# A change to a kernel

A Trainium2 kernel in raw Bass. Each change is traced through the code before it is run; then its result is given, and at the end why.

## The inputs

From the reference program:

~~~python
kernel_name = 'mk_conv_attn_hybrid_d2_conv_nchw128_r2_8d187c'
~~~

The reference program's inputs, by name, type and shape:

~~~text
x: float32 [4, 64, 32, 32]
L0_conv_gamma: float32 [64]
L0_conv_beta: float32 [64]
L0_conv_W_in: float32 [256, 64]
L0_conv_conv_w: float32 [128, 1, 4]
L0_conv_conv_b: float32 [128]
L0_conv_W_x: float32 [36, 128]
L0_conv_W_dt: float32 [128, 4]
L0_conv_b_dt: float32 [128]
L0_conv_A_log: float32 [128, 16]
L0_conv_D_skip: float32 [128]
L0_conv_W_out: float32 [64, 128]
L0_conv_W_p: float32 [64, 64]
L0_conv_b_p: float32 [64]
L0_conv_s1: float32 [1]
L0_conv_s2: float32 [1]
L1_attn_Wq: float32 [64, 64]
L1_attn_Wk: float32 [64, 64]
L1_attn_Wv: float32 [64, 64]
L1_ffn_ffn_w1: float32 [33, 19, 64, 256]
L1_ffn_ffn_b1: float32 [33, 19, 256]
L1_ffn_ffn_w2: float32 [33, 19, 256, 64]
L1_ffn_ffn_b2: float32 [33, 19, 64]
L1_ffn_wq: float32 [33, 19, 64, 64]
L1_ffn_wk: float32 [33, 19, 64, 64]
L1_ffn_wv: float32 [33, 19, 64, 64]
L1_ffn_wo: float32 [33, 19, 64, 64]
L1_ffn_attn_mask: bool [33, 19]
L1_ffn_ffn_mask: bool [33, 19]
~~~

## The kernel

This version passes the check below. Parts that the changes do not touch are left out, as marked.

~~~python
import concourse.bass as bass
from concourse import mybir
from contextlib import ExitStack
FP32 = mybir.dt.float32
BF16 = mybir.dt.bfloat16
I32 = mybir.dt.int32
U32 = mybir.dt.uint32
U8 = mybir.dt.uint8
ALU = mybir.AluOpType
ACT = mybir.ActivationFunctionType
AX = mybir.AxisListType
B, C, L = 4, 64, 1024
DI, NS, DR = 128, 16, 4
NSEQ = 2 * B
NSTEP, NOPS, HID = 33, 19, 256
XW = L + 4
HALF = 512
# ... lines 18 to 21 left out
IDN, PAIR, CEN, MEAN, CAUS, SELV, IOTA, PERM = 0, 128, 256, 384, 512, 640, 672, 744
CONSTW = PERM + C
MASKW = -(-NSTEP * NOPS // 4)
def atleast(eng, sem, value):
    if not isinstance(value, int) or value > 0:
        eng.wait_ge(sem, value)
# ... lines 28 to 30 left out
class Attention:
    GRP = T2C // 128
    def __init__(self, nc, ctx, w, causal, bufs=None):
        tag = "l1_" if causal else "ex_"
        def sb(name, shape):
            return ctx.enter_context(nc.sbuf_tensor(tag + name, shape, FP32))
        def ps(name, shape):
            return ctx.enter_context(nc.psum_tensor(tag + name, shape, FP32))
        def sem(name):
            return ctx.enter_context(nc.semaphore(tag + name))
# ... lines 41 to 58 left out
        for sem, count in counts:
            eng.sem_inc(sem, count)
    def prime_pe(self, pe):
        for sem, count in ((self.q_full, 4), (self.k_full, 4), (self.v_full, 4), (self.s_full, 2 * self.GRP),
                           (self.turned, 4 * self.GRP), (self.o_full, self.GRP)):
            pe.sem_inc(sem, count)
    def prime_act(self, act):
        for sem, count in ((self.q_out, 4), (self.v_act, 2), (self.p_done, 2 * self.GRP), (self.pts_act, 2 * self.GRP), (self.rb_out, self.GRP)):
            act.sem_inc(sem, count)
    def prime_dve(self, dve):
        for sem, count in ((self.k_out, 4), (self.v_dve, 2), (self.nm_done, 2 * self.GRP), (self.pts_dve, 2 * self.GRP),
                           (self.rc_done, self.GRP), (self.o_out, self.GRP)):
# ... lines 71 to 103 left out
    def pe_project_v(self, pe, k, src, wv, quads):
        nc = self.nc
        for m in quads:
            atleast(pe, (self.v_dve, self.v_act)[m % 2], 2 * k + m // 2)
            for j in range(4):
                g = 4 * m + j
                last = nc.tensor.matmul((self.ob, self.rb)[m % 2][:, j * 128:(j + 1) * 128],
# ... lines 111 to 132 left out
    def pe_scores(self, pe, k, g):
# ... lines 134 to 138 left out
        for a in range(0, plain, HALF):
            m = min(HALF, plain - a)
            for r in range(2):
                rows = slice(C * r, C * r + C)
                last = nc.tensor.matmul(self.s[r][:, o + a:o + a + m], self.qt[rows, g * 128:(g + 1) * 128],
# ... lines 144 to 152 left out
                nc.tensor.matmul(self.s[r][:, o + plain:o + n], self.w["less"][:, 0, :], self.w["less"][:, 1, :],
                                 start=False, stop=True, skip_group_check=True).then_inc(self.s_full, 1)
    def pe_turn(self, pe, k, g, r):
# ... lines 156 to 160 left out
        for h, (a, m) in enumerate(self.halves(g)):
# ... lines 162 to 170 left out
            for j in range(a, a + m, 128):
                last = nc.tensor.transpose(self.pt[:, o + j:o + j + 128], self.p[g % 2][r][:, j:j + 128],
                                           self.w["cst"][:, IDN:IDN + 128])
            last.then_inc(self.turned, 1)
    def pe_values(self, pe, k, g, early=None):
        nc, p, bank = self.nc, g // 8, (self.ob, self.rb)[g % 2]
# ... lines 177 to 187 left out
        done = self.evacs_done(k, g) + len(self.halves(g))
# ... lines 189 to 191 left out
        for j in range(n):
            for r in range(2):
                last = nc.tensor.matmul(bank[C * r:C * r + C, 0:128], self.vv[:, p * 8 + j, r, :],
# ... lines 195 to 263 left out
    def act_turned(self, act, k, g):
        o = self.turn_start(g, 1)
        for h, (a, m) in enumerate(self.halves(g)):
            act.wait_ge(self.turned, self.turns_done(k, g, 1) + h + 1)
            atleast(act, self.o_full, self.GRP * k + g - 1)
            self.nc.scalar.activation(self.pts[g % 2][1][:, a:a + m], self.pt[:, o + a:o + a + m], ACT.Copy).then_inc(self.pts_act, 1)
    def act_inverse(self, act, k, g):
        bank = (self.ob, self.rb)[g % 2]
        act.wait_ge(self.o_full, self.GRP * k + g + 1)
        atleast(act, self.o_out, self.GRP * k + g - 1)
        self.nc.scalar.activation(self.rs[:, g % 2, :], bank[:, 128:256], ACT.Copy).then_inc(self.rb_out, 1)
# ... lines 275 to 297 left out
def build_all(nc, w, inp, scr, out):
    ctx = ExitStack()
    with ctx:
        def sb(name, shape, dt=FP32):
            return ctx.enter_context(nc.sbuf_tensor(name, shape, dt))
        def ps(name, shape):
            return ctx.enter_context(nc.psum_tensor(name, shape, FP32))
        def sem(name):
            return ctx.enter_context(nc.semaphore(name))
        POOLED = (1, 4, 6, 8, 10, 12, 14)
        NP = len(POOLED)
        NHH, NHC, NCC, NDA, NDB, LAG = 4, 3, 4, 3, 2, 3
        LAST, UNITS, SKIP_AT, AHEAD = NSEQ - 1, NS * NSEQ, 8, 1
        u2_all = sb("u2_all", [DI, 2 * L])
        u2 = [u2_all[:, i * L:(i + 1) * L] for i in range(2)]
        gate_all = sb("gate_all", [DI, 2 * L])
        gate = [gate_all[:, i * L:(i + 1) * L] for i in range(2)]
        dt_all = sb("dt_all", [DI, 2 * L])
        dt = [dt_all[:, i * L:(i + 1) * L] for i in range(2)]
# ... lines 317 to 324 stand in the diff
        hc = [sb(f"hc_{i}", [DI, L]) for i in range(NHC)]
        cc = [sb(f"cc_{i}", [DI, L]) for i in range(NCC)]
        bb = [sb(f"bb_{i}", [DI, L]) for i in range(2 if NP else 0)]
        dbu = [sb(f"dbu_{i}", [DI, L]) for i in range(NDB if NP else 0)]
        ex, rl = sb("ex", [DI, L]), sb("rl", [DI, L])
        pb = [ps(f"pb_{i}", [DI, L]) for i in range(2)]
        px = [ps(f"px_{h}", [128, HALF]) for h in range(2)]
        py = ps("py", [DI, L])
        b_full, dbu_done, da_done, scan_done = sem("b_full"), sem("dbu_done"), sem("da_done"), sem("scan_done")
        pooled_done, hc_done, hc_used = sem("pooled_done"), sem("hc_done"), sem("hc_used")
# ... lines 335 to 342 stand in the diff
        scr_in = sem("scr_in")
        c_in = [sem(f"c_in{i}") for i in range(NCC)]
        bb_in = [sem(f"bb_in{i}") for i in range(2)]
        ident, xs = w["cst"][:, IDN:IDN + 128], w["xs"]
        def half(h):
            return slice(h * HALF, (h + 1) * HALF)
        def part(r):
            return slice(C * r, C * r + C)
        def pooled(u):
            return u % NS in POOLED
        def pool_count(u):
            return NP * (u // NS) + sum(1 for n in POOLED if n < u % NS)
        def own_count(u):
# ... lines 356 to 373 stand in the diff
            return full(2 * b + 3, ADD) + 1 if b < B - 1 else full_gate(LAST) + 1
        def freed(s):
            return 1 + 2 * (s - 1) + outs_before(s - 1) if s else 0
        def freed_out(b):
            return freed(2 * b + 3) + 2 if b < B - 1 else freed(NSEQ)
        cst = w["cst"]
# ... lines 380 to 387 left out
        sval = sb("sval", [2, 1])
        mixed_done, wp_out = sem("mixed_done"), sem("wp_out")
        a_in, bc0_full = sem("a_in"), [sem(f"bc0_full{h}") for h in range(2)]
        stats, mv = sb("stats", [128, 2, 2, 6]), sb("mv", [128, 2, 2])
        gm, gdev, grs = sb("gm", [128, 2]), sb("gdev", [128, 2]), sb("grs", [128, 2])
        z0, zn = [dbu[p] for p in range(2)], [hh[p] for p in range(2)]
        sq, sd = [dt[1], u2[1]], [dtu[1], yg[1]]
        aff = [[hc[0], hc[1]], [dt[1], dtu[1]]]
        dev_at = [[t[:, h * HALF:(h + 1) * HALF] for h in range(2)] for t in (pb[0], py)]
        var_at = [[px[h][:, :] for h in range(2)], [pb[0][:, h * HALF:(h + 1) * HALF] for h in range(2)]]
# ... lines 398 to 405 left out
        gsd_done, grs_done, z0_done, dev_done, sq_done, var_done = (
            sem("gsd_done"), sem("grs_done"), sem("z0_done"), sem("dev_done"), sem("sq_done"), sem("var_done"))
        sd_done, rs_done, zn_done, lo_set, hi_set, aff_done = (
            sem("sd_done"), sem("rs_done"), sem("zn_done"), sem("lo_set"), sem("hi_set"), sem("aff_done"))
        xs_in = [sem(f"xs_in{s}") for s in range(NSEQ)]
        late_turned, late_out, wpg_done, wp_full = sem("late_turned"), sem("late_out"), sem("wpg_done"), sem("wp_full")
        sel_done, small_done, skip_set = sem("sel_done"), sem("small_done"), sem("skip_set")
# ... lines 413 to 432 left out
        IN, MIX = 0, 1
# ... lines 434 to 478 left out
        def run(eng, attend, feed, select=None):
# ... lines 480 to 508 left out
        def store_chunk(eng, c, done):
            half_at = (c % 2) * HALF
            eng.dma_start(dst[c // 2, :, half_at:half_at + HALF], fin[c]).then_inc(done, 16)
# ... lines 512 to 514 left out
        block = ctx.enter_context(nc.Block())
        def pe_x(pe, s, h):
            atleast(pe, px_free[h], freed(s))
# ... lines 518 to 524 left out
            nc.tensor.matmul(px[h][:, :], w["wca"][:, s % 2, :], xs[:, at + 3:at + 3 + HALF], start=True, stop=False)
            nc.tensor.matmul(px[h][:, :], w["wcb"][:, s % 2, :], xs[:, at + 1:at + 1 + HALF], start=False, stop=True).then_inc(px_full[h], 1)
        def pe_bc(pe, s, h):
            pe.wait_ge(u_done, 2 * s + h + 1)
            if s:
# ... lines 530 to 547 stand in the diff
            if s:
                pe.wait_ge(px_free[h], freed(s) + 1)
            nc.tensor.matmul(px[h][:, :], w["wdt"][:, :], u2[s % 2][:, half(h)], start=True, stop=False,
                             skip_group_check=True).then_inc(px_full[h], 1)
        def pe_dt_add(pe, s, h):
            pe.wait_ge(ln_done, 2 * s + h + 1)
            nc.tensor.matmul(px[h][:, :], ident, ex[:, half(h)], start=False, stop=False, skip_group_check=True)
            nc.tensor.matmul(px[h][:, :], ident, rl[:, half(h)], start=False, stop=True,
                             skip_group_check=True).then_inc(px_full[h], 1)
        def pe_gate(pe, q, h):
            if q < LAST:
                pe.wait_ge(u_done, 2 * (q + 1) + h + 1)
            else:
                pe.wait_ge(px_free[h], freed(NSEQ))
            rows = part(h)
            for t in range(2):
                at = xs_at(q) + t * HALF + 3 + h
                last = nc.tensor.matmul(px[h][part(t), :], w["wg"][rows, q % 2, rows], xs[rows, at:at + HALF], start=True, stop=True)
            last.then_inc(px_full[h], 1)
        def pe_b(pe, u):
            if u >= UNITS or pooled(u):
# ... lines 569 to 578 stand in the diff
                return
            q, n = divmod(u, NS)
            pe.wait_ge(hc_done, u + 1)
            for r in range(2):
                if n == 0:
                    atleast(pe, y_free, 2 * (q - 1) + r + 1)
                for t in range(2):
                    last = nc.tensor.matmul(py[part(t), half(r)], ident[part(r), part(r)], hc[u % NHC][part(r), half(t)],
                                            start=(n == 0), stop=(n == NS - 1), skip_group_check=True)
                last.then_inc(hc_used, 1)
        def pe_skip(pe, q):
            for r in range(2):
                for t in range(2):
                    nc.tensor.matmul(py[part(t), half(r)], w["dskd"][part(r), part(r)], u2[q % 2][part(r), half(t)],
                                     start=False, stop=False, skip_group_check=True)
        def pe_out_early(pe, b):
            for h in range(2):
                pe.wait_ge(px_free[h], freed_out(b))
                if b == B - 1:
                    pe.wait_ge(g_done, 2 * LAST + h + 1)
            for s in range(2):
                for h in range(2):
                    at, rows = (s * B + b) * XW + 3 + h * HALF + h, slice(C * h, C * h + C)
                    to = part(b % 2)
                    nc.tensor.matmul(px[h][to, :], w["skip"][rows, s, to], xs[rows, at:at + HALF], start=(s == 0), stop=False, skip_group_check=True)
        def pe_out_late(pe, b):
            to = part(b % 2)
            for r in range(2):
                pe.wait_ge(y_free, 2 * (2 * b + 1) + r + 1)
                for s in range(2):
                    for t in range(2):
                        last = nc.tensor.matmul(px[t][to, :], w["wo"][part(t), part(r)], yg[s][part(t), half(r)],
                                                start=False, stop=(r == 1 and s == 1), skip_group_check=True)
                        if r == 1 and s == 1:
                            last.then_inc(px_full[t], 1)
# ... lines 614 to 620 left out
        WDT = len(early)
# ... lines 622 to 626 left out
        def pe_turn(pe, n):
# ... lines 628 to 640 left out
            src, rows, to, _ = turns[n]
# ... lines 642 to 666 left out
        def pe_mid_dev(pe, call, c):
# ... lines 668 to 673 left out
            src = w["xm2"] if call == IN else t1
# ... lines 675 to 692 left out
        def pe_v(pe, m):
            pe.wait_ge(zq_done, 2 * (m // 2) + 2)
            for j in range(4):
                g = 4 * m + j
                last = nc.tensor.matmul(v_at[m][:, j * 128:(j + 1) * 128], zq[:, g * 128:(g + 1) * 128], w["wv1"][:, :],
# ... lines 698 to 773 left out
        def pe_feed(pe, k, ka, e, n, b):
            pe.wait_ge(hid_loaded, HID_LOADS * k + HID_LOADS)
            pe_hidden(pe, k, ka, 0)
            for c in range(NCH):
# ... lines 778 to 787 left out
                for m, made in ((0, zh_act), (1, zh_dve)):
                    pe.wait_ge(made, 2 * (NCH * k + c) + 2)
                    for r in range(2):
                        last = nc.tensor.matmul(py[C * r:C * r + C, col(c % 2)], w2[:, m, :], zh[c % 2][r][m],
                                                start=(m == 0), stop=(m == 1), skip_group_check=True)
                last.then_inc(z2_full, 1)
# ... lines 794 to 797 left out
        def _(pe):
# ... lines 799 to 820 left out
                pe_bc(pe, 0, h)
            pe_late(pe)
            pe_wp(pe)
# ... lines 824 to 835 stand in the diff
                pe_b(pe, u + 1)
                pe_sum(pe, u - LAG)
                for h in range(2):
                    if q < LAST:
                        if n == 0:
# ... lines 841 to 853 stand in the diff
                    if q % 2 == 0 and q > 0:
                        if n == 13 and h == 0:
# ... lines 856 to 863 left out
            pe_first_pair(pe, NS)
# ... lines 865 to 934 left out
        def act_x(act, s, h):
            act.wait_ge(px_full[h], full(s, X))
            if s >= 2:
# ... lines 938 to 958 stand in the diff
            nc.scalar.activation(rl[:, half(h)], px[h][:, :], ACT.Relu, bias=w["bdt"][:, :]).then_inc(d_read, 1)
        def act_one(act, s, h):
            act.wait_ge(d_read, 2 * s + h + 1)
            nc.scalar.activation(ex[:, half(h)], ex[:, half(h)], ACT.Exp, scale=-1.0).then_inc(e_done, 1)
            act.wait_ge(e_done, 2 * s + h + 1)
            nc.scalar.activation(px[h][:, :], ex[:, half(h)], ACT.Identity, bias=w["mone"][:, :], scale=-1.0).then_inc(one_done, 1)
        def act_ln(act, s, h):
            act.wait_ge(lost_done, 2 * s + h + 1)
            nc.scalar.activation(px[h][:, :], px[h][:, :], ACT.Ln, scale=-1.0).then_inc(ln_done, 1)
        def act_dt_out(act, s, h):
            act.wait_ge(px_full[h], full(s, ADD))
            atleast(act, scan_done, NS * (s - 1))
# ... lines 971 to 973 left out
            nc.scalar.activation(dt[s % 2][:, half(h)], px[h][:, :], ACT.Copy).then_inc(dt_done, 1)
        def act_gate(act, q, h):
            act.wait_ge(px_full[h], full_gate(q))
            atleast(act, y_free, 2 * (q - 2) + h + 1)
            nc.scalar.activation(gate[q % 2][:, half(h)], px[h][:, :], ACT.Silu).then_inc(g_done, 1)
        def act_exp(act, u):
            if u >= UNITS:
                return
            q, n = divmod(u, NS)
            if n == 0:
# ... lines 984 to 990 stand in the diff
                k = own_count(u)
                if k >= NDA:
                    behind = next(v for v in range(u - NDA, -1, -1) if not pooled(v) and own_count(v) == k - NDA)
                    act.wait_ge(scan_done, behind + 1)
                to = da[k % NDA]
            nc.scalar.activation(to[:, :], dt[q % 2][:, :], ACT.Exp, scale=w["aneg"][:, n:n + 1]).then_inc(da_done, 1)
        def act_out(act, b, h):
            act.wait_ge(px_full[h], full_out(b))
            r, at = C * (b % 2), (b // 2) * L + h * HALF
            nc.scalar.activation(w["xm2"][r:r + C, at:at + HALF], px[h][r:r + C, :], ACT.Copy).then_inc(xm_done, 1)
            act.wait_ge(xm_done, 2 * b + h + 1)
            act.sem_inc(px_free[h], 1)
# ... lines 1003 to 1016 left out
        def act_q(act, c):
            act.wait_ge(at.q_full, c + 1)
            nc.scalar.activation(at.qt[:, col(c)], qk[c][0], ACT.Copy, scale=SCALE).then_inc(at.q_out, 1)
        def act_v(act, m):
            act.wait_ge(at.v_full, m + 1)
            nc.scalar.activation(at.values(m), v_at[m].rearrange("p (g c) -> p g c", c=C), ACT.Copy).then_inc(at.v_act, 1)
# ... lines 1023 to 1029 stand in the diff
                if n == 3:
                    act_mid_sq(act, IN, c)
                if n == 7:
# ... lines 1033 to 1043 left out
        def act_inverse(act, g):
            if g in (4, 6):
                act.wait_ge(at.o_full, g + 1)
            if g == 4:
                nc.scalar.activation(token[:, 128:129], px[0][:, 256:257], ACT.Square).then_inc(token_done, 1)
            if g == 6:
                nc.scalar.activation(token[:, 129:130], px[0][:, 257:258], ACT.Ln, bias=w["eps"][:, :]).then_inc(token_done, 1)
# ... lines 1051 to 1069 left out
        def act_feed(act, k, ka, e, n, b):
            for c in range(NCH):
                for r in range(2):
# ... lines 1073 to 1075 left out
                    nc.scalar.activation(zh[c % 2][r][0], bank(pb[r], 0), ACT.Relu, bias=b1[:, 0:1]).then_inc(zh_act, 1)
# ... lines 1077 to 1084 left out
        def _(act):
            act.dma_start(cst[:, :], inp["consts"]).then_inc(cst_in, 16)
# ... lines 1087 to 1091 left out
            for r in range(2):
                act.dma_start(nat[part(r), NO, :].rearrange("p (t d) -> p t d", t=2),
                              inp["W_out"][:, part(r)].unsqueeze(1).broadcast_to((C, 2, C))).then_inc(act_w_in, 16)
# ... lines 1095 to 1097 left out
            def square(p, h):
                act.wait_ge(dev_done, 2 * p + h + 1)
                nc.scalar.activation(sq[p][:, half(h)], dev_at[p][h], ACT.Square).then_inc(sq_done, 1)
            def log(p, h):
                act.wait_ge(var_done, 2 * p + h + 1)
                nc.scalar.activation(sd[p][:, half(h)], var_at[p][h], ACT.Ln, bias=w["eps"][:, :]).then_inc(sd_done, 1)
            def inverse(p, h):
                act.wait_ge(sd_done, 2 * p + h + 1)
                nc.scalar.activation(sd[p][:, half(h)], sd[p][:, half(h)], ACT.Exp, scale=-0.5).then_inc(rs_done, 1)
# ... lines 1107 to 1111 left out
            def raised(h):
# ... lines 1113 to 1116 left out
                nc.scalar.activation(xs[C:128, 4 + h * HALF:4 + (h + 1) * HALF], zn[0][0:C, half(h)], ACT.Identity,
# ... lines 1118 to 1128 left out
                square(1, h)
            act.wait_ge(a_in, 16)
            nc.scalar.activation(w["aneg"][:, :], a_log, ACT.Exp).then_inc(a_exp, 1)
# ... lines 1132 to 1138 stand in the diff
                log(1, h)
            act.preload_act_table_set("exp_and_others")
            for h in range(2):
# ... lines 1142 to 1146 left out
            for u in range(UNITS):
                q, n = divmod(u, NS)
# ... lines 1149 to 1151 left out
                    act_exp(act, u + 2)
                for h in range(2):
                    if q < LAST:
# ... lines 1155 to 1171 stand in the diff
                    if q % 2 == 0 and q > 0 and n == 15:
                        act_out(act, q // 2 - 1, h)
                if q == LAST:
# ... lines 1175 to 1234 left out
        def dve_lost(dve, s, h):
            dve.wait_ge(one_done, 2 * s + h + 1)
            nc.vector.scalar_tensor_tensor(ex[:, half(h)], px[h][:, :], 1.0, ex[:, half(h)],
                                           ALU.add, ALU.add).then_inc(lost_done, 1)
# ... lines 1239 to 1248 left out
        def dve_unit(dve, u):
# ... lines 1250 to 1255 left out
            else:
                k = own_count(u)
                dve.wait_ge(b_full, k + 1)
                nc.vector.tensor_tensor(pb[u % 2][:, :], pb[u % 2][:, :], dtu[q % 2][:, :], ALU.mult).then_inc(dbu_done, 1)
# ... lines 1260 to 1263 left out
            nc.vector.tensor_tensor_scan(hh[u % NHH][:, :], decay[:, :], drive[:, :], 0.0,
                                         ALU.mult, ALU.add).then_inc(scan_done, 1)
        def dve_y(dve, q):
            for h in range(2):
                dve.wait_ge(hc_used, 2 * NS * (q + 1) - 1 + h)
                if q >= 2 and h == 0:
                    for t in range(2):
                        dve.wait_ge(px_full[t], full_out(q // 2 - 1))
                nc.vector.tensor_tensor(yg[q % 2][:, half(h)], py[:, half(h)], gate[q % 2][:, half(h)], ALU.mult).then_inc(y_free, 1)
        def dve_turned(dve, n):
            to, by = (w["wdt"][:, :], 1.0) if n == WDT else turns[n][2:]
            dve.wait_ge(turned, n + 1)
            nc.vector.tensor_scalar(to, turn_at(n, to.shape), by, None, ALU.mult).then_inc(turn_out, 1)
# ... lines 1277 to 1282 left out
        def dve_group(dve, p):
# ... lines 1284 to 1288 left out
            nc.vector.scalar_tensor_tensor(gdev[:, here], gdev[:, here], gdev[:, here], pg[p][:, 1:2], ALU.mult, ALU.add).then_inc(gn_chain, 1)
        def dve_normed(dve, p, h):
# ... lines 1291 to 1293 left out
            nc.vector.tensor_scalar(z0[p][:, half(h)], w["xst"][:, at:at + HALF], gm[:, p:p + 1], grs[:, p:p + 1],
                                    ALU.subtract, ALU.mult).then_inc(z0_done, 1)
        def dve_zn(dve, p, h):
            dve.wait_ge(rs_done, 2 * p + h + 1)
            nc.vector.tensor_tensor(zn[p][:, half(h)], dev_at[p][h], sd[p][:, half(h)], ALU.mult).then_inc(zn_done, 1)
        def dve_lowered(dve, h):
            dve.wait_ge(zn_done, h + 1)
            if h == 0:
                dve.wait_ge(turn_out, 3)
# ... lines 1303 to 1311 stand in the diff
            if n == 0:
                dve.wait_ge(late_out, 1)
                nc.vector.tensor_scalar(wpg, wpT, w["gam"][:, :], None, ALU.mult).then_inc(wpg_done, 1)
        def dve_t1(dve, c):
            dve.wait_ge(ln_rs, nth(IN, c) + 1)
            dve.wait_ge(map_full, c + 1)
            nc.vector.tensor_tensor(mid[c], mid[c], sd_at(c), ALU.mult).then_inc(za_done, 1)
            dve.wait_ge(za_done, c + 1)
            nc.vector.scalar_tensor_tensor(t1[:, col(c)], mid[c], w["bp"][:, :], xst[:, col(c)], ALU.add, ALU.add).then_inc(t1_done, 1)
        def dve_zq(dve, c):
# ... lines 1322 to 1324 left out
            nc.vector.tensor_tensor(zq[:, col(c)], mid[c], sd_at(c), ALU.mult).then_inc(zq_done, 1)
# ... lines 1326 to 1337 left out
        def finish(dve, g):
            here, temp = slice(g * 128, g * 128 + 128), o[:, (g % 8) * 128:(g % 8) * 128 + 128]
            if g == 6:
# ... lines 1341 to 1343 left out
                nc.vector.tensor_tensor(token[:, 0:1], px[0][:, 256:257], token[:, 129:130], ALU.mult).then_inc(token_done, 1)
            if g == 8:
                dve.wait_ge(at.rb_out, g + 1)
                dve.wait_ge(row_full, 1)
                nc.vector.tensor_copy(row[:, 0:NOPS], px[0][0:1, 256:256 + NOPS]).then_inc(pick, 1)
# ... lines 1349 to 1351 left out
        def dve_h(dve, c):
            dve.wait_ge(ln_rs, LN3 + c + 1)
            nc.vector.tensor_tensor(hn[:, col(c)], last_dev[c], last_sd(c), ALU.mult).then_inc(h_att, 1)
# ... lines 1355 to 1399 left out
        def write_word(dve, j, b):
# ... lines 1401 to 1404 left out
            nc.vector.tensor_reduce(nxt, w["code"][0:1, bass.DynSlice(at_step, NSTEP, NOPS)], AX.X, ALU.min).then_inc(pick, 1)
# ... lines 1406 to 1414 left out
            dve.sem_inc(word_done, 1)
# ... lines 1416 to 1419 left out
        def _(dve):
# ... lines 1421 to 1424 left out
            for slot, lo, hi in ((NCA, 3, 2), (NCB, 1, 0)):
                for part, tap in ((0, lo), (1, hi)):
                    nc.vector.tensor_scalar(nat[:, slot, C * part:C * part + C], win[:, 0, :],
                                            conv_w[:, tap:tap + 1], None, ALU.mult).then_inc(scaled, 1)
# ... lines 1429 to 1448 left out
            nc.vector.tensor_tensor(w["bp"][:, :], w["vcol"][:, 0, 5:6], pb[0][:, 128:129], ALU.add).then_inc(wp_out, 1)
            dve.wait_ge(a_exp, 1)
            nc.vector.tensor_scalar(w["aneg"][:, :], w["aneg"][:, :], -1.0, None, ALU.mult).then_inc(small_done, 1)
# ... lines 1452 to 1463 stand in the diff
                q, n = divmod(u, NS)
                if n == LAG and q > 0:
                    dve_y(dve, q - 1)
# ... lines 1467 to 1475 stand in the diff
            for c in range(2):
                dve_k(dve, c)
# ... lines 1478 to 1555 left out
        def pool_codes(pool):
            n = NSTEP * NOPS
            for h in range(2):
                pool.wait_ge(px_full[h], full_out(B - 1))
            nc.gpsimd.memset(w["code"][:, n:], 1000.0).then_inc(code_chain, 1)
            pool.wait_ge(mask_in, 32)
            pool.wait_ge(y_free, 2 * NSEQ)
            nc.gpsimd.tensor_copy(flags[:, :, :], mask_words.bitcast(U8).rearrange("a (i b) -> a i b", i=2)[:, :, 0:n]).then_inc(code_chain, 1)
            pool.wait_ge(code_chain, 2)
            nc.gpsimd.tensor_scalar(flags[:, 1, :], flags[:, 1, :], 2.0, None, ALU.mult).then_inc(code_chain, 1)
# ... lines 1566 to 1568 left out
            nc.gpsimd.tensor_scalar(flags[:, 1, :], flags[:, 0, :], 0.0, 1000.0, ALU.is_equal, ALU.mult).then_inc(code_chain, 1)
# ... lines 1570 to 1572 left out
            nc.gpsimd.tensor_tensor(w["code"][:, 0:n].rearrange("a (b o) -> a b o", o=NOPS),
                                    flags[:, 0, :].rearrange("a (b o) -> a b o", o=NOPS),
                                    cst[0:1, IOTA:IOTA + NSTEP].unsqueeze(2).broadcast_to((1, NSTEP, NOPS)), ALU.add).then_inc(code_chain, 1)
        @block.gpsimd
        def _(pool):
# ... lines 1578 to 1592 left out
            for slot, lo, hi in ((0, 3, 2), (1, 1, 0)):
                for part, tap in ((0, lo), (1, hi)):
                    nc.gpsimd.tensor_scalar(nat2[:, slot, C * part:C * part + C].rearrange("p (y x) -> p y x", y=8), shuffled(win[:, 0, :]),
                                            conv_w[:, tap:tap + 1], None, ALU.mult).then_inc(mixed_done, 1)
# ... lines 1597 to 1599 left out
            nc.gpsimd.tensor_copy(nat2[0:6, 3, :].rearrange("p (r y x) -> p r y x", r=2, y=8),
                                  vecs.rearrange("p (r x y) -> p r y x", r=2, y=8)).then_inc(mixed_done, 1)
            pool.wait_ge(s_in, 32)
# ... lines 1603 to 1612 stand in the diff
                pool.wait_ge(zn_done, 2 * p + 2)
                nc.gpsimd.tensor_scalar(aff[p][kind][:, :], zn[p][:, :], w["vcol"][:, kind, 3:4], w["vcol"][:, kind, 4:5],
                                        ALU.mult, ALU.add).then_inc(aff_done, 1)
# ... lines 1616 to 1618 left out
            for k in range(2):
                rows = slice(C * k, C * k + C)
                for i, at in ((0, IDN + C * k), (1, PERM)):
                    for r in range(2):
                        nc.gpsimd.tensor_scalar(w["skip"][rows, i, C * r:C * r + C], cst[rows, at:at + C],
                                                w["scol"][rows, i:i + 1], None, ALU.mult).then_inc(skip_set, 1)
                pool.wait_ge(skip_set, 4 * k + 4)
            nc.gpsimd.tensor_scalar(w["dskd"][:, :], cst[:, IDN:IDN + 128], w["dsk"][:, :], None, ALU.mult).then_inc(sel_done, 1)
# ... lines 1627 to 1647 left out
        def sp_attend(sp, k, kf, e, n):
            settle(sp, wo_full, NCH * k, passed)
            for i, name in enumerate(("wq", "wk", "wv", "wo")):
                src = inp[name].rearrange("b o i j -> i (b o) j")[:, bass.ds(e, 1), :].rearrange("i a j -> i (a j)")
                for r in range(2):
                    s = slice(C * r, C * r + C)
                    sp.dma_start(wa[i][s, s], src).then_inc(att_loaded, 16)
        def sp_feed(sp, k, ka, e, n, b):
# ... lines 1656 to 1660 left out
            sp.dma_start(b1.unsqueeze(2), sb1, allow_slow_non_contiguous=True).then_inc(hid_loaded, 16)
            s2 = inp["ffn_w2"].rearrange("b o (m i) j -> i (b o) m j", m=2)[:, bass.ds(e, 1), :, :].rearrange("i a m j -> i (a m) j")
            sp.dma_start(w2, s2).then_inc(ffn_loaded, 16)
            sb2 = inp["ffn_b2"].rearrange("b o i -> i (b o)")[:, bass.ds(e, 1)]
# ... lines 1665 to 1681 stand in the diff
            if u >= UNITS or not pooled(u):
# ... lines 1683 to 1689 stand in the diff
        def _(sp):
            xd = inp["x"].rearrange("(p r) c h w -> p (r c) (h w)", r=2)
            for p in range(2):
# ... lines 1693 to 1698 left out
            for i, name in ((3, "gamma"), (4, "beta"), (5, "b_p")):
                sp.dma_start(vecs[i:i + 1, :].rearrange("a (r c) -> a r c", r=2),
                             inp[name].rearrange("(a r c) -> a r c", a=1, r=1).broadcast_to((1, 2, C))).then_inc(vec_in, 16)
# ... lines 1702 to 1714 left out
            for u in range(UNITS):
                q, n = divmod(u, NS)
                if u == 4:
                    for s in range(4, NSEQ):
# ... lines 1719 to 1726 left out
            for loaded, count in ((att_loaded, ATT_LOADS), (hid_loaded, HID_LOADS), (ffn_loaded, FFN_LOADS)):
                sp.sem_inc(loaded, count)
# ... lines 1729 to 1740 left out
def program(nc, inp, out):
    ctx = ExitStack()
    with ctx:
        shapes = {"cst": [128, CONSTW], "bp": [128, 1],
                  "eps": [128, 1], "mone": [128, 1], "wp": [128, 128], "wq1": [128, 128], "wk1": [128, 128], "wv1": [128, 128],
                  "xm2": [128, T2C], "xst": [128, T2C], "xs": [128, NSEQ * XW], "wts": [128, 12 * 128]}
        scan_only = {"vcol": [128, 2, 6], "scol": [128, 2], "aneg": [128, NS]}
        w = {name: ctx.enter_context(nc.sbuf_tensor("w_" + name, shape, FP32)) for name, shape in shapes.items()}
        at = 0
        for name, parts in (("wca", 2), ("wcb", 2), ("wg", 2), ("wbc", 0), ("wdt", 0), ("dskd", 0), ("wo", 0), ("skip", 2)):
            cols = w["wts"][:, at:at + 128 * (parts or 1)]
            w[name] = cols.rearrange("p (s c) -> p s c", s=2) if parts else cols
            at += 128 * (parts or 1)
        w["code"] = w["wts"][0:1, 0:2 * NSTEP * NOPS + NOPS]
# ... lines 1755 to 1761 stand in the diff
            w[name] = w["vcol"][:, 0, i:i + 1]
        build_all(nc, w, inp, scr, out)
def constants():
# ... lines 1765 to 1767 left out
    t[:, IDN:IDN + 128] = np.eye(128)
    t[:, PAIR:PAIR + 128] = 0.5 * (r[:, None] // 2 == r[None, :] // 2)
    i = np.arange(C)
    t[:, PERM:PERM + C] = r[:, None] % C == (i % 8) * 8 + i // 8
    same = (r[:, None] // C == r[None, :] // C)
# ... lines 1773 to 1779 stand in the diff
def kernel(**inputs):
    import numpy as np
    import concourse.bacc as bacc
# ... lines 1783 to 1791 left out
    for name, a in arrays.items():
        inp[name[3:]] = nc.dram_tensor(name, a.shape, mybir.dt.from_np(a.dtype), kind="ExternalInput").ap()
# ... lines 1794 to 1797 left out
~~~

## The check

Each version is built for the chip and then run in the instruction-level simulator with its race detector on. The run must end, and the outputs must be finite and agree with the reference within bounds. A version can fail by a data race, a semaphore race, a deadlock, NaN or inf, wrong values, a read of memory that it has not written, or a refusal by the build. The simulator fills memory that was never written with NaN and refuses most reads of bytes that still belong to an earlier tile.

## Change 1, to the kernel above

~~~diff
--- before.py
+++ after.py
@@ -317,8 +317,7 @@
         dtu_all = sb("dtu_all", [DI, 2 * L])
         dtu = [dtu_all[:, i * L:(i + 1) * L] for i in range(2)]
         yg = [sb(f"yg_{i}", [DI, L]) for i in range(2)]
-        bc3 = [sb(f"bc3_{i}", [128, L], BF16) for i in range(2)]
-        bcf = sb("bcf", [32, L])
+        bcs = [sb(f"bcs_{i}", [128, HALF]) for i in range(2)]
         da = [sb(f"da_{i}", [DI, L]) for i in range(NDA)]
         hh_all = sb("hh_all", [DI, NHH * L])
         hh = [hh_all[:, i * L:(i + 1) * L] for i in range(NHH)]
@@ -335,8 +334,7 @@
         y_free, xm_done = sem("y_free"), sem("xm_done")
         px_full = [sem(f"px_full{h}") for h in range(2)]
         px_free = [sem(f"px_free{h}") for h in range(2)]
-        u_done, hi_done, mid_done, lo_done, bcf_done = (
-            sem("u_done"), sem("hi_done"), sem("mid_done"), sem("lo_done"), sem("bcf_done"))
+        u_done, bc_done = sem("u_done"), sem("bc_done")
         g_done, d_read, e_done, one_done, lost_done, ln_done, dt_done, dtu_done = (
             sem("g_done"), sem("d_read"), sem("e_done"), sem("one_done"), sem("lost_done"),
             sem("ln_done"), sem("dt_done"), sem("dtu_done"))
@@ -356,18 +354,13 @@
             return u - pool_count(u)
         def outs_before(q):
             return max(0, (q - 1) // 2)
-        X, GATE, BC, BHI, BMID, DT, ADD = range(1, 8)
+        X, GATE, BC, DT, ADD = range(1, 6)
         def full(s, piece):
             if s == 0:
                 return {X: 1, DT: 2, ADD: 3}[piece]
-            return 3 + 7 * (s - 1) + outs_before(s - 1) + piece
+            return 3 + 5 * (s - 1) + outs_before(s - 1) + piece
         def bc_at(s, h):
             return px[h][:, :] if s else pb[1][:, h * HALF:(h + 1) * HALF]
-        def wait_bc(eng, s, h, piece):
-            if s:
-                eng.wait_ge(px_full[h], full(s, piece))
-            else:
-                eng.wait_ge(bc0_full[h], piece - GATE)
         def full_gate(q):
             return full(q + 1, GATE if q < LAST else X)
         def full_out(b):
@@ -530,18 +523,7 @@
                 pe.wait_ge(g_done, 2 * (s - 1) + h + 1)
             else:
                 pe.wait_ge(turn_out, len(turns))
-            nc.tensor.matmul(bc_at(s, h), w["wbc"][:, :], u2[s % 2][:, half(h)], start=True, stop=False,
-                             skip_group_check=True).then_inc(px_full[h] if s else bc0_full[h], 1)
-        def pe_bc_less_hi(pe, s, h):
-            pe.wait_ge(hi_done, 2 * s + h + 1)
-            if s == 0:
-                pe.wait_ge(sel_done, 4)
-            pe.wait_ge(bcf_done, 2 * s + h + 1)
-            nc.tensor.matmul(bc_at(s, h), w["less"][:, 0, :], bc3[s % 2][:, half(h)], start=False, stop=False,
-                             skip_group_check=True).then_inc(px_full[h] if s else bc0_full[h], 1)
-        def pe_bc_less_mid(pe, s, h):
-            pe.wait_ge(mid_done, 2 * s + h + 1)
-            nc.tensor.matmul(bc_at(s, h), w["less"][:, 1, :], bc3[s % 2][:, half(h)], start=False, stop=True,
+            nc.tensor.matmul(bc_at(s, h), w["wbc"][:, :], u2[s % 2][:, half(h)], start=True, stop=True,
                              skip_group_check=True).then_inc(px_full[h] if s else bc0_full[h], 1)
         def pe_dt(pe, s, h):
             pe.wait_ge(u_done, 2 * s + h + 1)
@@ -569,10 +551,11 @@
                 return
             q, n = divmod(u, NS)
             if n == 0:
-                pe.wait_ge(lo_done, 2 * q + 2)
+                pe.wait_ge(bc_done, 2 * q + 2)
             atleast(pe, scan_done, u - 1)
             for h in range(2):
-                last = nc.tensor.matmul(pb[u % 2][:, half(h)], w["sel"][:, n, :], bc3[q % 2][:, half(h)], start=True, stop=True)
+                last = nc.tensor.matmul(pb[u % 2][:, half(h)], cst[part(h), SELV + n:SELV + n + 1].broadcast_to((C, 128)),
+                                        bcs[q % 2][part(h), :], start=True, stop=True)
             last.then_inc(b_full, 1)
         def pe_sum(pe, u):
             if u < 0:
@@ -824,12 +807,9 @@
             for h in range(2):
                 pe_var(pe, 1, h)
             for h in range(2):
-                pe_bc_less_hi(pe, 0, h)
-            for h in range(2):
                 pe_dt_add(pe, 0, h)
-            for h in range(2):
-                pe_bc_less_mid(pe, 0, h)
-            pe.wait_ge(sel_done, 5)
+            pe.wait_ge(sel_done, 1)
+            pe.wait_ge(sd_done, 4)
             pe_b(pe, 0)
             for u in range(UNITS):
                 q, n = divmod(u, NS)
@@ -841,13 +821,9 @@
                             pe_x(pe, q + 1, h)
                         if n == 3:
                             pe_bc(pe, q + 1, h)
-                        if n == 4:
-                            pe_bc_less_hi(pe, q + 1, h)
-                        if n == 6:
-                            pe_bc_less_mid(pe, q + 1, h)
-                        if n == 7:
+                        if n == 5:
                             pe_dt(pe, q + 1, h)
-                        if n == 10 + h:
+                        if n == 8 + h:
                             pe_dt_add(pe, q + 1, h)
                     if n == 1:
                         pe_gate(pe, q, h)
@@ -938,21 +914,18 @@
                 act.wait_ge(hc_used, 2 * (NS * (s - 2) + SKIP_AT) + 2)
                 act.wait_ge(dtu_done, 2 * (s - 2) + h + 1)
             nc.scalar.activation(u2[s % 2][:, half(h)], px[h][:, :], ACT.Silu, bias=w["cb"][:, :]).then_inc(u_done, 1)
-        def act_hi(act, s, h):
-            wait_bc(act, s, h, BC)
-            atleast(act, b_full, own_count(NS * (s - 1)))
-            nc.scalar.activation(bc3[s % 2][:, half(h)], bc_at(s, h), ACT.Copy).then_inc(hi_done, 1)
+        def act_bc(act, s, h):
             if s:
-                act.wait_ge(scr_in, 16 * s)
-                nc.scalar.activation(bcf[:, half(h)], px[h][0:32, :], ACT.Copy).then_inc(bcf_done, 1)
-        def act_mid(act, s, h):
-            act.wait_ge(px_full[h], full(s, BHI))
-            nc.scalar.activation(bc3[s % 2][64:128, half(h)], px[h][64:128, :], ACT.Copy).then_inc(mid_done, 1)
-        def act_lo(act, s, h):
-            act.wait_ge(px_full[h], full(s, BMID))
-            nc.scalar.activation(bc3[s % 2][96:128, half(h)], px[h][96:128, :], ACT.Copy).then_inc(lo_done, 1)
-            act.wait_ge(lo_done, 2 * s + h + 1)
-            act.sem_inc(px_free[h], 1)
+                act.wait_ge(px_full[h], full(s, BC))
+            else:
+                act.wait_ge(bc0_full[h], 1)
+            if s >= 2:
+                act.wait_ge(b_full, own_count(NS * (s - 1)))
+                act.wait_ge(scr_in, 32 * (s - 1))
+            nc.scalar.activation(bcs[s % 2][part(h), :], bc_at(s, h)[part(h), :], ACT.Copy).then_inc(bc_done, 1)
+            if s:
+                act.wait_ge(bc_done, 2 * s + h + 1)
+                act.sem_inc(px_free[h], 1)
         def act_dt(act, s, h):
             act.wait_ge(px_full[h], full(s, DT))
             nc.scalar.activation(ex[:, half(h)], px[h][:, :], ACT.Abs, bias=w["bdt"][:, :])
@@ -984,7 +957,7 @@
                 act.wait_ge(dt_done, 2 * q + 2)
             if pooled(u):
                 if u == 1:
-                    act.wait_ge(lo_done, 2)
+                    act.wait_ge(bc_done, 2)
                 atleast(act, scan_done, u - 1)
                 to = pb[u % 2]
             else:
@@ -1023,7 +996,6 @@
         def act_first_pair(act, n):
             if n == 2:
                 act.preload_act_table_set("natural_log_exp_and_others")
-                act.wait_ge(lo_done, 2 * NSEQ)
                 for i, at_col in enumerate((IDN, CAUS)):
                     nc.scalar.activation(w["less"][:, i, :], cst[:, at_col:at_col + 128], ACT.Copy).then_inc(mask_set, 1)
             for c in range(2):
@@ -1132,7 +1104,7 @@
             for h in range(2):
                 act_x(act, 0, h)
             act.preload_act_table_set("exp_and_others")
-            for piece in (act_dt, act_one, act_hi, act_ln):
+            for piece in (act_dt, act_one, act_bc, act_ln):
                 for h in range(2):
                     piece(act, 0, h)
             for h in range(2):
@@ -1155,17 +1127,13 @@
                         if n == 1:
                             act_x(act, q + 1, h)
                         if n == 4:
-                            act_hi(act, q + 1, h)
-                        if n == 5:
-                            act_mid(act, q + 1, h)
-                        if n == 6:
-                            act_lo(act, q + 1, h)
-                        if n == 8 + h:
+                            act_bc(act, q + 1, h)
+                        if n == 6 + h:
                             act_dt(act, q + 1, h)
                             act_one(act, q + 1, h)
-                        if n == 10:
+                        if n == 8:
                             act_ln(act, q + 1, h)
-                        if n == 11 + h:
+                        if n == 9 + h:
                             act_dt_out(act, q + 1, h)
                     if n == 2:
                         act_gate(act, q, h)
@@ -1303,9 +1271,6 @@
                 dve.wait_ge(pad_set, 1)
             nc.vector.tensor_scalar(xs[0:C, 3 + h * HALF:3 + (h + 1) * HALF], zn[0][0:C, half(h)], w["gam"][0:C, :], w["bet"][0:C, :],
                                     ALU.mult, ALU.add).then_inc(lo_set, 1)
-        def dve_copied(dve, to, src, ready, done):
-            dve.wait_ge(*ready)
-            nc.vector.tensor_copy(to, src).then_inc(done, 1)
         def dve_late(dve, n):
             dve.wait_ge(late_turned, n + 1)
             nc.vector.tensor_copy(late[n][1], late_at(n)).then_inc(late_out, 1)
@@ -1452,12 +1417,7 @@
             for h in range(2):
                 dve_lost(dve, 0, h)
             for h in range(2):
-                dve_copied(dve, bcf[:, half(h)], bc_at(0, h)[0:32, :], (hi_done, h + 1), bcf_done)
-            for h in range(2):
-                dve_copied(dve, bc3[0][64:128, half(h)], bc_at(0, h)[64:128, :], (bc0_full[h], 2), mid_done)
-            for h in range(2):
                 dve_zn(dve, 1, h)
-                dve_copied(dve, bc3[0][96:128, half(h)], bc_at(0, h)[96:128, :], (bc0_full[h], 3), lo_done)
             for h in range(2):
                 dve_dtu(dve, 0, h)
             for u in range(UNITS):
@@ -1467,9 +1427,9 @@
                 dve_unit(dve, u)
                 for h in range(2):
                     if q < LAST:
+                        if n == 7 + h:
+                            dve_lost(dve, q + 1, h)
                         if n == 9 + h:
-                            dve_lost(dve, q + 1, h)
-                        if n == 11 + h:
                             dve_dtu(dve, q + 1, h)
                 if q == LAST:
                     dve_first_pair(dve, n)
@@ -1603,10 +1563,6 @@
             pool.wait_ge(s_spread, 1)
             nc.gpsimd.tensor_scalar(svec, svec, sval[:, :], None, ALU.mult).then_inc(s_spread, 1)
             pool.wait_ge(cst_in, 16)
-            nc.gpsimd.tensor_scalar(w["less"][:, 0, :], cst[:, IDN:IDN + 128], -1.0, None, ALU.mult).then_inc(sel_done, 1)
-            nc.gpsimd.tensor_scalar(w["less"][:, 1, 0:96], cst[:, IDN:IDN + 96], 0.0, None, ALU.mult).then_inc(sel_done, 1)
-            nc.gpsimd.tensor_scalar(w["less"][:, 1, 96:128], cst[:, IDN + 96:IDN + 128], -1.0, None, ALU.mult).then_inc(sel_done, 1)
-            nc.gpsimd.tensor_copy(w["sel"][:, :, :], cst[:, SELV:SELV + NS].unsqueeze(2).broadcast_to((128, NS, 128))).then_inc(sel_done, 1)
             def affine(p, kind):
                 if kind and p == 0:
                     pool.wait_ge(turn_out, WDT + 5)
@@ -1665,17 +1621,18 @@
             for r in range(2):
                 sp.dma_start(b2[C * r:C * r + C, :], sb2).then_inc(ffn_loaded, 16)
         def sp_scratch(sp, s):
-            sp.wait_ge(bcf_done, 2 * s + 2)
+            sp.wait_ge(bc_done, 2 * s + 2)
             if s >= 2:
                 for i in range(NCC):
                     sp.wait_ge(c_in[i], 16 * len([u for u in range(NS * (s - 1)) if u % NCC == i]))
                 for i in range(2 if NP else 0):
                     sp.wait_ge(bb_in[i], 16 * ((NP * (s - 1) + 1 - i) // 2))
-            sp.dma_start(scr[s % 2, :, :], bcf[:, :]).then_inc(scr_in, 16)
+            for h in range(2):
+                sp.dma_start(scr[s % 2, :, half(h)], bcs[s % 2][C * h:C * h + 32, :]).then_inc(scr_in, 16)
         def sp_c(sp, u):
             q, n = divmod(u, NS)
             if n == 0:
-                sp.wait_ge(scr_in, 16 * (q + 1))
+                sp.wait_ge(scr_in, 32 * (q + 1))
             atleast(sp, hc_done, u - NCC + 1)
             sp.dma_start(cc[u % NCC][:, :], scr[q % 2, NS + n:NS + n + 1, :].broadcast_to((128, L))).then_inc(c_in[u % NCC], 16)
         def sp_b(sp, u):
@@ -1683,7 +1640,7 @@
                 return
             k, (q, n) = pool_count(u), divmod(u, NS)
             if n < 3:
-                sp.wait_ge(scr_in, 16 * (q + 1))
+                sp.wait_ge(scr_in, 32 * (q + 1))
             atleast(sp, pooled_done, k - 1)
             sp.dma_start(bb[k % 2][:, :], scr[q % 2, n:n + 1, :].broadcast_to((128, L))).then_inc(bb_in[k % 2], 16)
         @block.sync
@@ -1755,7 +1712,6 @@
         w["t2"], w["h"] = w["xs"][:, 2 * XW:2 * XW + T2C], w["xs"][:, B * XW:B * XW + T2C]
         for name, shape in scan_only.items():
             w[name] = ctx.enter_context(nc.sbuf_tensor("w_" + name, shape, FP32))
-        w["sel"] = ctx.enter_context(nc.sbuf_tensor("w_sel", [128, NS, 128], BF16))
         w["less"] = ctx.enter_context(nc.sbuf_tensor("w_less", [128, 2, 128], BF16))
         scr = nc.dram_tensor("scr", (2, 32, L), FP32, kind="Internal").ap()
         for i, name in enumerate(("cb", "bdt", "dsk", "gam", "bet")):
@@ -1773,7 +1729,7 @@
     t[:, MEAN:MEAN + 128] = same / C
     t[:, CEN:CEN + 128] = np.eye(128) - same / C
     t[:, CAUS:CAUS + 128] = np.where(r[None, :] <= r[:, None], 0.0, -1e30)
-    for part in (0, 64, 96):
+    for part in (0, 64):
         t[part:part + 32, SELV:SELV + 32] = np.eye(32)
     t[:, IOTA:IOTA + 72] = 4 * np.arange(72)
     return t
~~~

### Trace

1. Hunks in order.
- Buffers: `bc3` (BF16, two) and `bcf` leave; `bcs` (two, [128, 512] FP32) arrives.
- Semaphores: `hi_done`, `mid_done`, `lo_done`, `bcf_done` leave; `bc_done` arrives.
- `full`: pieces go from 7 to 5 per sequence; `wait_bc` leaves.
- `pe_bc` becomes one closed matmul; the two `less` matmuls leave.
- `pe_b` takes a broadcast FP32 column of `cst` and 64 rows of `bcs`.
- PE start: `sel_done` 5 becomes 1; `sd_done` 4 is new.
- PE loop: dt at n=5, add at 8+h.
- ACT: `act_bc` replaces hi/mid/lo; the u==1 wait changes; `lo_done` leaves `act_first_pair`; dt, ln and dt_out move two units earlier.
- DVE: copies leave; lost at 7+h, dtu at 9+h.
- Pool: four `less`/`sel` writes leave.
- SP: scratch becomes two DMAs; `scr_in` waits scale by 32.
- `w["sel"]` leaves; the SELV constant keeps row blocks 0 and 64.

2. Do the `px_full` counts match? For s>=1 the PE increments each bank for x, gate, bc, dt, add: five. s=0 gives 3. `full(1, X)` = 3+0+0+1 = 4, `full(1, DT)` = 7, `full(1, ADD)` = 8, `full(2, X)` = 9. The issue order is n=0 x, 1 gate, 3 bc, 5 dt, 8+h add, with outputs from 13 on. That is the order of the numbers `X, GATE, BC, DT, ADD = range(1, 6)`.

3. `px_free`: `freed(s)` assumes two frees per s>=1 and one for s=0. `act_bc` does `act.sem_inc(px_free[h], 1)` only `if s:`, as `act_lo` did in the loop (at s=0 the DVE copy made no such increment). `pe_dt` waits `freed(s) + 1`, which is the `act_bc` free. The other free comes from left-out lines that did not change.

4. Is the data right? Formerly blocks 0, 64 and 96 of the product were summed as hi+mid+lo, so each block of 32 rows carries the same B/C rows. Half 0 now keeps rows 0:64 of bank 0; half 1 keeps rows 64:128 of bank 1. The selector for h=1 is `cst[64:128, SELV+n]`, an eye in 64:96 and zeros in 96:128, since the constant now reads `for part in (0, 64)`. With block 96 still set, half 1 would double; it is gone. Rows 32:64 meet zero selectors. A NaN there would survive, but the earlier `act_hi` copied all 128 rows into `bc3` and multiplied them by the same zeros in a passing run, so they are finite. Broadcasting one selector column over 128 output columns gives row n on every partition.

5. Is the matmul legal? lhsT is [64, 128] FP32 with step 0, rhs [64, 512] FP32, both starting at partition 0 or 64; the output is [128, 512] = 2048 bytes, one bank. The row tiles differ but so do the banks (`half(h)` of `pb`), so the PSUM page's warning on different row tiles in one bank is not met. The single increment sits on the last matmul; by the Trainium skill's TensorE page matmuls complete in program order. The skill does not say whether a zero-step stationary pattern is refused; dim 0 steps one row, which is the rule given for partitions.

6. The `bcs` slot lifetime. Sequence s writes slot s%2, last used by s-2. PE readers: `b_full >= own_count(NS * (s - 1))`; s=2 gives own_count(16) = 9, all the PE-made units of sequence 0. DMA readers: `scr_in >= 32 * (s - 1)`; s=2 gives 32, both scratch DMAs of sequence 0. First readers: PE waits `bc_done >= 2*q+2` at n=0; SP waits the same in `sp_scratch`. For s=7 the waits are own_count(96) = 54 and 192, which fit.

7. Can `scr_in` be met by a mix? Two DMAs of one sequence share it, and the DMA page warns about shared semaphores. Every wait asks for the whole 32(q+1). `sp_c` at n=0 waits for it on SP. The next sequence's scratch waits for `bc_done` 2s+2, made at ACT n=4 of the previous sequence. The SP position of `sp_scratch` is left out; if it comes after that sequence's `sp_c` at n=0, later increments cannot stand in. It must at least stand behind such a wait on SP for reads of `scr` to progress: ACT reaches n=4 only after unit 1's pooled path has used `bb`, loaded after a wait on `scr_in`. That alone orders the earlier 32 before the next scratch.

8. The DRAM side: `scr[s % 2, :, half(h)]` is [32, 512], its source `bcs[...][C*h:C*h+32, :]` is [32, 512]. The reuse waits on `c_in` and `bb_in` stay.

9. PE start. `pb[0]` is `var_at[1]`, read by `log(1, h)` with `sd_done` up to 4. The old path went through `lo_done`, behind `dve_zn`. The new `pe.wait_ge(sd_done, 4)` covers it directly. Does it cycle? `log` waits for `var_done`, from `pe_var(1, h)`, issued before. ACT reaches `log` after `act_ln(0, h)`, which waits for `dve_lost`, which needs only `one_done`. `act_bc(0, h)` waits for `bc0_full` 1, from a `pe_bc` issued earlier. No cycle.

10. Is the DVE read of `py` (`dev_at[1]`) still ahead of `pe_sum`? `sel_done` 1 comes from `dskd`, after Pool's `pool.wait_ge(zn_done, 2 * p + 2)` with p=1. This closes it. All four removed `sel_done` increments match 5 becoming 1.

11. `pb[1]` holds the s=0 product. ACT's unit 1 exp writes it after `bc_done` 2, and PE's unit 3 writes it after `scan_done` 2. Both follow the reads.

12. Does the shifted schedule deadlock? At ACT n=8, `act_exp` of unit 9 waits for `scan_done` 4, so unit 3 is scanned. Then ln for h=1 waits for `dve_lost` h=1, issued after unit 8 at DVE n=8. `one_done` for it came at ACT n=7, where unit 8's exp needs only unit 6. PE stops at n=8 on `ln_done`, having issued unit 9's B and sum of unit 5; DVE unit 8 is pooled. dtu h=0 at DVE n=9 and h=1 at n=10 need PE n=8 and n=9. At PE n=5, dt waits for `act_bc` at ACT n=4, behind the exp of unit 4, pooled, and so behind the scan of unit 2. The pooled pattern is even from 4 to 14, so a shift of two keeps the relations.

13. Do earlier writes hit older readers? For s=1, `dt[1]` and `dtu[1]` are also `aff[1]`, and SP issues xs DMAs from u==4. The guards would stand in left-out lines of `act_dt_out` and `dve_dtu`, which are unchanged; not decided here. `ex` and `rl` of the prior sequence are read by PE before `full(s-1, ADD)`, which ACT has waited for.

14. `w["less"]` now has its first write in `act_first_pair`; no earlier reader remains, and `mask_set` announces it. SBUF shrinks: 4 KiB of `bc3`, 4 KiB of `bcf` and 4 KiB of `sel` leave, 4 KiB enters.

15. Weighing. No fault was found. The riskiest new access is `pe_b` reading `bcs[q % 2]`, closed by `pe.wait_ge(bc_done, 2 * q + 2)` and, against overwriting, by `act.wait_ge(b_full, own_count(NS * (s - 1)))`. Left over are the unseen guards on the s=1 buffers and the zero-step stationary operand. The forecast is a pass.

Verdict before the run: it passes the check (chance of passing: 86 in 100).

### Result

The version passed the check. It also gave the right result on a Trainium2 chip.

## Why change 1 passed

A near version failed with a data race:

~~~text
PsumBankConflict: PSUM bank conflict (core 0): PE WRITE(pb_0) and the earlier Activation READ(pb_0) both use PSUM bank 0, partitions 0-31, and nothing orders them: the earlier instruction is Activation instruction #39 and engine PE is only synchronized with Activation instructions through #38.
Prior Instruction I-3458 : ACT Activation wait:S[var_done]>=3 out=[dt.float32@yg_1_set:[[1024, 128], [1, 512]]] in=[dt.float32@pb_0_set:[[1024, 128], [1, 512]], dt.float32@w_eps_set:[[1, 128], [1, 1]], 1, 0] func=ActivationFunctionType.Ln  update:S[sd_done]++1
[cut]
~~~

From that version to this one:

~~~diff
--- before.py
+++ after.py
@@ -810,4 +810,5 @@
                 pe_dt_add(pe, 0, h)
             pe.wait_ge(sel_done, 1)
+            pe.wait_ge(sd_done, 4)
             pe_b(pe, 0)
             for u in range(UNITS):
~~~

The easiest place to break was `pb[0]` at the start. `var_at[1]` puts the second pair's variance there. ACT's `log(1, h)` reads it, and `pe_b(pe, 0)` overwrites it.

Before the change, PE was ordered after those reads indirectly. `pe_b` waited for `lo_done` 2, the DVE copies making it stood after `dve_zn(dve, 1, h)`, and that waits for `rs_done`, which follows `log`. Now `pe_b` waits for `bc_done` 2, raised by `act_bc(0, h)`, which ACT issues before `log(1, h)`. That wait, the `ln_done` waits in `pe_dt_add` and `pe.wait_ge(sel_done, 1)` leave the log reads uncovered, as the near version had all of them and raced.

`pe.wait_ge(sd_done, 4)` closes this: each of the four log calls adds one, so 4 means both halves of pair 1 were read.

The near version lacked only that line. Its message names the ACT `Ln` on `pb_0` that waits for `var_done` 3 and raises `sd_done`, which is `log(1, 0)`. It says PE was synchronized only through instruction #38, likely `act_ln(0, 1)`. The PE write is likely `pe_b(pe, 0)`, as the message gives no id for it. The message supplies the rule, and the Trainium skill's PSUM page agrees: two engines in one bank and quadrant must be ordered.

The trace in hindsight. The forecast was right. Step 9 decided it: it found that `log(1, h)` reads `pb[0]`, that the old protection ran through `lo_done` behind `dve_zn`, and that `sd_done` 4 replaces it. Step 10 is false in its reason. If `sel_done` 1 came after Pool's wait for `zn_done` 4, PE would already be ordered after `rs_done` and so after `log(1, h)`, and the near version, which has `pe.wait_ge(sel_done, 1)`, could not have shown this race. The `py` read is more likely ordered through `hc_done`: `pe_sum` waits for it, and DVE issues `dve_zn(dve, 1, h)` before its first scan; the lines that raise `hc_done` are not printed. The recounts hold: `full(2, X)` = 9, `own_count(96)` = 54, `scr_in` 192, and 12 KiB leaving against 4 KiB entering. Step 7 rested on the unprinted place of `sp_scratch`, and step 13 left the unprinted guards on `dt[1]` and `dtu[1]` undecided. The simulator pass settles these for the checker, and settles that the builder accepts the zero-step stationary operand. The separate chip run gave the right result with that operand.

To carry over. When a removed chain of copies also carried a wait, list every reuse of the PSUM bank that the chain ordered, and check that the replacement semaphore is raised after the last old reader, not merely by the same engine earlier.
